# A change to a kernel

A Trainium2 kernel in raw Bass. Each change is traced through the code before it is run; then its result is given, and at the end why.

## The inputs

From the reference program:

~~~python
kernel_name = 'mk_flamingo_gated_d4_seqx_r8_c030b7'
~~~

The reference program's inputs, by name, type and shape:

~~~text
x: float32 [4, 256, 256]
ctx_512: float32 [4, 256, 64]
g_xattn: float32 [4]
g_ffn: float32 [4]
L0_xattn_W_k: float32 [64, 64]
L0_xattn_b_k: float32 [64]
L0_xattn_ln_gamma: float32 [256]
L0_xattn_ln_beta: float32 [256]
L0_ffn_gate_w: float32 [256, 8]
L0_ffn_gate_b: float32 [8]
L0_ffn_expert_w: float32 [8, 256, 256]
L0_ffn_expert_b: float32 [8, 256]
L1_xattn_Wq: float32 [256, 256]
L1_xattn_Wkv_expand: float32 [512, 64]
L1_xattn_Wout: float32 [256, 256]
L1_ffn_w_gate: float32 [1024, 256]
L1_ffn_w_up: float32 [1024, 256]
L1_ffn_w_down: float32 [256, 1024]
L2_xattn_Wq: float32 [64, 64]
L2_xattn_Wk: float32 [64, 64]
L2_xattn_gamma_raw: float32 []
L2_ffn_w12: float32 [8, 256, 256]
L2_ffn_w3: float32 [8, 256, 128]
L2_ffn_router_w: float32 [8, 256]
L2_ffn_expert_bias: float32 [8]
L2_ffn_sw1: float32 [1024, 256]
L2_ffn_sw2: float32 [1024, 256]
L2_ffn_sw3: float32 [256, 1024]
L3_ffn_W_router: float32 [8, 256]
L3_ffn_W_sgate: float32 [1, 256]
L3_ffn_Ws_gate_up: float32 [256, 1408]
L3_ffn_Ws_down: float32 [704, 256]
L3_ffn_We_gate_up: float32 [8, 256, 352]
L3_ffn_We_down: float32 [8, 176, 256]
~~~

## The kernel

This version passes the check below. Parts that the changes do not touch are left out, as marked.

~~~python
from contextlib import ExitStack
import concourse.bass as bass
from concourse import mybir
F32 = mybir.dt.float32
BF16 = mybir.dt.bfloat16
U32 = mybir.dt.uint32
ALU = mybir.AluOpType
ACT = mybir.ActivationFunctionType
X = mybir.AxisListType.X
P = 128
B, S, D, C = 4, 256, 256, 64
T = S // P
DC = D // P
W = T * D
E = 8
H_FFN = 1024
HC = H_FFN // P
# ... lines 18 to 20 left out
NH1, HD1 = 16, 16
NH3, KV3, HD3 = 32, 8, 8
G3 = NH3 // KV3
K1 = 6 * HD1
K3 = 6 * HD3
G1 = 4
M1 = G1 * (HD1 + 1)
QUAD, HALF = 32, 16
# ... lines 29 to 32 left out
BANK = 512
# ... lines 34 to 38 left out
class Signal:
    def __init__(self, sem, per=1, credit=0):
        self.sem, self.per, self.credit = sem, per, credit
    def count(self, n, k=None):
        return n * self.per + (self.per if k is None else k) + self.credit
    def free(self, n, k=0):
        return n * self.per + k + 1
class Fills:
    def __init__(self, filled, filled_before, slots, drained, drained_before, keys):
        self.filled, self.filled_before, self.slots = filled, filled_before, slots
# ... lines 49 to 53 left out
    def slot(self, i, key):
        return self.slots[self.place(i, key)]
    def drained(self, i, key):
        return self.banks_drained[self.place(i, key)]
    def empty(self, i, key):
        j, m = self.index[i, key], len(self.slots)
        return self.drained_before[j % m] + j // m
    def full(self, i, key):
        return self.filled_before + self.index[i, key] + 1
    def read(self, i, key):
        return self.empty(i, key) + 1
class Space:
    def __init__(self, tensor, at=0):
        self.tensor, self.at = tensor, at
    def take(self, n, dt=F32, parts=P):
        words = n if dt is F32 else (n + 1) // 2
        view = self.tensor[0:parts, self.at:self.at + words]
        self.at += words
        assert self.at <= self.tensor.shape[1], (self.at, self.tensor.shape)
        return view if dt is F32 else view.bitcast(dt)
def flamingo_gated(nc, x, ctx_512, g_xattn, g_ffn, W_k0, b_k0, ln_gamma, ln_beta, gate_w, gate_b, expert_w, expert_b,
                   Wq1, Wkv1, Wout1, w_gate, w_up, w_down, Wq2, Wk2, gamma_raw, w12, w3, router_w, expert_bias,
                   sw1, sw2, sw3, W_router, W_sgate, Ws_gate_up, Ws_down, We_gate_up, We_down, consts, out):
    with ExitStack() as ctx:
# ... lines 78 to 82 left out
        xs = sb("xs", [P, B, W])
# ... lines 84 to 86 left out
        ident, hadamard, iota8 = con[:, 0:P], con[:, P:2 * P], con[:, 4 * P:4 * P + E]
        conb = sb("conb", [P, 4 * P], BF16)
        identb, mask_q, mask_k, onesb = (conb[:, k * P:(k + 1) * P] for k in range(4))
        bias3 = sb("bias3", [P, E * D], BF16)
        small = Space(sb("small", [P, 1600]))
        graw, gt, gt0_half = small.take(8), small.take(8), small.take(1)
# ... lines 93 to 115 left out
        sp3 = Space(early)
# ... lines 117 to 137 left out
        def carve(*parts):
            made = []
            for s in range(2):
                sp = Space(arena[s])
                made.append([sp.take(*p) for p in parts])
            return [list(v) for v in zip(*made)]
        xn, xnT, cx, ctxT = carve((W,), (W,), (T * C,), (S, F32, C))
        base = (W + W + T * C + S,)
        _, kv0, kvT0, oT0, z0, e0 = carve(base, (T * C,), (S, F32, C), (S, F32, C), (T * S,), (T * S,))
        _, acc0, qkT, sim, work, th, aa = carve(base, (W,), (2 * S, F32, C), (T * S,), (T * S,), (T * S,), (T * S,))
        rexp = [shared[:, t * 2048:(t + 1) * 2048] for t in range(T)]
        _, qT1, kT1, nmax1, sh1, shT1, rec1 = carve(base, (NH1 * S, BF16), (NH1 * S, BF16), (T * NH1,),
# ... lines 150 to 152 left out
        ks1 = [sph.take(T * NH1 * (K1 + 2), BF16) for _ in range(2)]
        rest1 = [late[:, k * W:(k + 1) * W] for k in range(2)]
        sp1 = Space(late, 2 * W + 4 * C)
        vpad1 = [sp1.take(T * NH1 * M1) for _ in range(2)]
        xoT1 = [sp1.take(W) for _ in range(2)]
        pexp1 = [late[:, 12288 - (k + 1) * 768:12288 - k * 768] for k in range(2)]
# ... lines 159 to 171 stand in the diff
        sph = Space(shared)
        stacks3.append((sph.take(T * NH3 * 64, BF16), sph.take(T * KV3 * P, BF16)))
        stack3 = [stacks3[k] for k in (0, 0, 1, 0)]
        oT13 = [arena[s][:, base[0]:base[0] + 2 * BANK] for s in range(2)]
        _, xq, ha, hb, yqT = carve((2 * W,), (W, BF16), (T * H_FFN,), (T * H_FFN,), (T * H_FFN, BF16))
# ... lines 177 to 180 left out
        _, hsT2, hrT2 = carve(base, (HC * S,), (T * E * P,))
# ... lines 182 to 184 left out
        _, hsT3, hrT3 = carve(base, (SC3 * S,), (T * RC3 * P,))
# ... lines 186 to 195 left out
        filled = {g: sem("filled_" + g) for g in "ABC"}
        def sig(name, per=1, credit=0):
            return Signal(sem(name), per, credit)
        normed = {l: k * B for k, l in enumerate(("l0x", "l0f", "l1x", "l1f", "l2f", "l3x", "l3f"))}
        xn_ready = sig("xn_ready")
        cx_ready = {l: sig(f"{l}_cx_ready") for l in ("l0x", "l0f", "l1x")}
        l0_z_ready, l0_e_ready = sig("l0_z_ready"), sig("l0_e_ready")
        l0_pick_ready, rexp_free = sig("l0_pick_ready"), sig("rexp_free", T, 2)
        aa_ready, sim1_ready = sig("aa_ready"), sig("sim1_ready")
        q1_ready, k1_ready = ({l: sig(f"{l}_{n}") for l in ("l1x",)} for n in ("q1_ready", "k1_ready"))
        qparts_ready, kparts_ready = ({l: sig(f"{l}_{n}") for l in ("l1x", "l3x")}
# ... lines 207 to 215 stand in the diff
        lg3_ready, sc3_ready = sig("lg3_ready"), sig("sc3_ready")
        x_done = sig("x_done")
        with_credit = (rexp_free, pv_done["l1x"], pv_done["l3x"])
        counts, drains, loop_start = {g: 0 for g in "ABCV"}, [1] * 8, {}
        def plan(loop, turns, **groups):
            loop_start[loop] = list(drains)
            made = {}
            for g, (firsts, wide, keys) in groups.items():
                keys = keys if isinstance(keys, tuple) else (keys,) * turns
                keys = [(i, key) for i in range(turns) for key in keys[i]]
                made[g] = Fills(filled.get(g), counts[g], [psum[:, k * BANK:(k + wide) * BANK] for k in firsts],
                                [bank_drained[k] for k in firsts], [drains[k] for k in firsts], keys)
                counts[g] += len(keys)
                for j in range(len(keys)):
                    drains[firsts[j % len(firsts)]] += 1
            return made
        def streams(*stages):
            return [(k[0], s, *k[1:]) for stage in stages for s in range(2) for k in stage]
        pl = {}
        pl["prep0"] = plan("prep0", 1, A=([0, 1, 2], 1, [("w64",), ("xT", 0), ("xT", 1)]))
        pl["l0x"] = plan("l0x", TURNS, A=([0, 1, 2, 3, 4], 1, streams([("cT",)], [("kv",)], [("oT",)], [("sim",)], [("xT",)])))
        pl["l0f"] = plan("l0f", TURNS,
                         A=([6, 7], 1, streams([("gate",)], [("xT",)])),
                         B=([0, 1, 2, 3], 1, streams([("ex", t, k) for t in range(T) for k in range(E // 2)])),
                         C=([4, 5], 1, streams([("cT",)], [("qk",)], [("sim",)]) + [("AT", 0), ("AT", 1)]))
        pl["prep1"] = plan("prep1", 1, A=([0, 1, 2, 3], 1, [("wq",), ("wkv",), ("wout",)]))
        pl["l1x"] = plan("l1x", TURNS,
# ... lines 243 to 247 left out
                         B=([0, 2], 2, streams([("q",)], [("kv",)], [("sc", k) for k in range(NH1 // 2)])),
                         V=([6], 2, streams([("pv",)])))
        pl["prep1b"] = plan("prep1b", 1, A=([0, 1, 2, 3], 1, [("tern", w, k) for w in range(3) for k in range(2)]))
        pl["prep2a"] = plan("prep2a", 1, A=([0, 1, 2, 3], 1, [("sw", w, k) for w in range(3) for k in range(4)]))
        pl["l1f"] = plan("l1f", TURNS,
                         A=([6, 7], 1, streams([("qT",)], [("xT",)], [("yT", 0), ("yT", 1)], [("dn",)])),
                         B=([0, 1, 2, 3], 1, streams([(w, t, h) for t in range(T) for h in range(2) for w in "gu"])),
                         C=([4, 5], 1, streams([("hT", t, h) for t in range(T) for h in range(2)],
# ... lines 256 to 261 left out
        pl["l2f"] = plan("l2f", TURNS,
                         A=([6, 7], 1, (gated2(("xT", 0), ("xT", 1)), gated2())),
                         B=([0, 1, 2, 3], 1, streams([("sh", j) for j in range(HC)]
# ... lines 265 to 285 stand in the diff
            return f, wide, [(key, *place) for key, place in zip(column_keys(n), places)]
        FIRST_COLUMNS, FIRST_MAX = 10, 17
        def columns_beside(u):
            return [u - FIRST_COLUMNS] if 0 <= u - FIRST_COLUMNS < 6 else []
        def maxima_beside(u):
            n = 4 * HC - FIRST_MAX
            return range(max(0, u - FIRST_MAX) * 32 // n, max(0, u + 1 - FIRST_MAX) * 32 // n)
        pl["l3f"] = plan("l3f", TURNS,
# ... lines 294 to 296 left out
                         B=([0, 1, 2, 3], 1, streams([("sh", j) for j in range(SC3)]
                                                     + [("ro", t, k) for t in range(T) for k in range(E)])))
        def q3d(v, *dims):
            names = "abcd"[:len(dims)]
            return v.rearrange(f"p ({' '.join(names)}) -> p {' '.join(names)}", **dict(zip(names, dims)))
# ... lines 302 to 306 left out
        def _(sp):
# ... lines 308 to 338 left out
            sp.wait_ge(pl["l0f"]["B"].filled, pl["l0f"]["B"].full(TURNS - 1, ("ex", 1, T - 1, E // 2 - 1)))
            load(q3d(raw_sw[2], T, H_FFN), sw3.rearrange("(o p) i -> p o i", p=P), "sw3")
            f = pl["l1x"]["A"]
            for i in range(TURNS):
                for s in range(2):
                    sp.wait_ge(f.drained(i, ("shT", s)), f.read(i, ("shT", s)))
                    for r in range(2):
                        sp.dma_start(qT1[s][K1 + r:K1 + r + 1, :], shT1[s][r * NH1:(r + 1) * NH1, :])\
                          .then_inc(shift_in["l1x"].sem, 16)
            sp.wait_ge(pl["prep2a"]["A"].filled, pl["prep2a"]["A"].full(0, ("sw", 1, 3)))
            load(q3d(raw_w12, E * 2, D), w12.rearrange("e (h p) d -> p (e h) d", p=P), "w12")
            sp.wait_ge(pl["prep2a"]["A"].filled, pl["prep2a"]["A"].full(0, ("sw", 2, 3)))
# ... lines 351 to 354 left out
            sp.wait_ge(pl["l1f"]["A"].filled, pl["l1f"]["A"].full(TURNS - 1, ("dn", 1)))
            sp.wait_ge(pl["prep2b"]["A"].filled, pl["prep2b"]["A"].full(0, ("r",)))
            load(q3d(ws_gu, DC, 2 * H_S3), Ws_gate_up.rearrange("(c p) h -> p c h", p=P), "l3")
            load(q3d(ws_dn, SC3, D)[:, 0:SC3 - 1], Ws_down[0:(SC3 - 1) * P, :].rearrange("(j p) o -> p j o", p=P), "l3")
            load(q3d(ws_dn, SC3, D)[0:H_S3 - (SC3 - 1) * P, SC3 - 1], Ws_down[(SC3 - 1) * P:H_S3, :], "l3")
# ... lines 360 to 373 stand in the diff
                    n = 2 * i + s
                    sp.wait_ge(x_done.sem, x_done.count(n))
                    sp.dma_start(out_v[n], q3d(xs[:, n, :], T, D)).then_inc(stored, 16)
            sp.wait_ge(stored, 16 * B)
        @block.gpsimd
        def _(pool):
# ... lines 380 to 389 left out
            pool.partition_all_reduce(wsums, wsum, P, bass.bass_isa.ReduceOp.add).then_inc(wsum_ready, 1)
# ... lines 391 to 439 left out
                pool.wait_ge(xn_ready.sem, xn_ready.count(normed["l3x"] + n))
# ... lines 441 to 448 left out
                pool.drain().then_inc(qparts_ready["l3x"].sem, 1)
# ... lines 450 to 463 left out
                pool.drain().then_inc(kparts_ready["l3x"].sem, 1)
            def value_parts(n):
# ... lines 466 to 468 left out
                pool.drain().then_inc(v_ready.sem, 1)
# ... lines 470 to 481 left out
            f, _, parts = columns_of(0)
# ... lines 483 to 486 left out
            pads(stacks3[1])
            key_parts(2)
            query_parts(2)
# ... lines 490 to 496 stand in the diff
            def banks_free(loop):
                for k in range(8):
                    pe.wait_ge(bank_drained[k], loop_start[loop][k])
            def turn(f, i, key, blocks, idn, dt=F32):
                pe.wait_ge(f.drained(i, key), f.empty(i, key))
                v = f.slot(i, key)
                v = v if dt is F32 else v.bitcast(dt)
                if blocks[0][2].shape[1] < P:
                    own_instruction(pe)
                for parts, at, src in blocks:
                    k = src.shape[0]
                    last = pe.transpose(v[0:parts, at:at + k], src, idn[0:k, 0:k])
                last.then_inc(f.filled, 1)
# ... lines 510 to 516 left out
            def next_turned(f, i):
                for s in range(2):
                    pe.wait_ge(f.drained(i, ("xT", s)), f.read(i, ("xT", s)))
# ... lines 520 to 616 left out
            def attention(layer, i, turn_columns, score_max, n_max, nshift, sh, score_exp, values, n_exp, token_blocks,
# ... lines 618 to 623 left out
                def tokens(s):
                    fv = pl[layer]["V"]
# ... lines 626 to 664 left out
                    pe.wait_ge(ready["l1x"].sem, ready["l1x"].count(2 * i + s))
# ... lines 666 to 671 left out
            def max1(i, s, k):
                pe.wait_ge(fa.drained(i, ("max", s, k)), fa.empty(i, ("max", s, k)))
                v = fa.slot(i, ("max", s, k))
                t, heads, nk = (0, range(4 * k, 4 * k + 4), P) if k < 4 else (1, range(2 * k - 8, 2 * k - 6), S)
# ... lines 676 to 691 left out
            def values1(i, s, m):
                pv, p = pl["l1x"]["V"].slot(i, ("pv", s)), pexp1[m % 2]
# ... lines 694 to 730 left out
                    pe.wait_ge(cx_ready["l1x"].sem, cx_ready["l1x"].count(2 * i + s))
# ... lines 732 to 828 left out
            def logits(f, i, s, wT, n):
                pe.wait_ge(f.drained(i, ("gate", s)), f.empty(i, ("gate", s)))
# ... lines 831 to 836 left out
            def shared_up(f, i, s, j, rows, gate_at, up_at, w_g, w_u, width):
                pe.wait_ge(f.drained(i, ("sh", s, j)), f.empty(i, ("sh", s, j)))
                v = f.slot(i, ("sh", s, j))
                for half, wT, at in ((0, w_g, gate_at), (1, w_u, up_at)):
                    for c in range(DC):
# ... lines 842 to 872 stand in the diff
                                   kT3[n][r:r + K3, j * S:(j + 1) * S], start=True, stop=True)
                mm.then_inc(f.filled, 1)
            def beside2(u):
# ... lines 876 to 882 stand in the diff
                for s in range(2):
                    logits(fa, i, s, r2T, E)
                def turn_hidden(s):
                    for t in range(T):
                        pe.wait_ge(fb.drained(i, ("ro", s, t, E // 2 - 1)), fb.read(i, ("ro", s, t, E // 2 - 1)))
# ... lines 888 to 890 left out
                for s in range(2):
# ... lines 892 to 897 left out
                    for t in range(T):
                        for k in range(E // 2):
                            if i == TURNS - 1:
                                beside2((2 * s + 1) * HC + t * E // 2 + k)
                            pe.wait_ge(fb.drained(i, ("ro", s, t, k)), fb.empty(i, ("ro", s, t, k)))
                            v = fb.slot(i, ("ro", s, t, k))
                            for c in range(DC):
                                at = c * E * 2 * H_R2 + k * BANK
                                mm = pe.matmul(v, xnT[s][:, c * S + t * P:c * S + (t + 1) * P], w12T[:, at:at + BANK],
                                               start=(c == 0), stop=(c == DC - 1))
                            mm.then_inc(fb.filled, 1)
                for s in range(2):
# ... lines 910 to 916 stand in the diff
                    v = fa.slot(i, ("dn", s))
                    pe.wait_ge(fb.drained(i, ("sh", s, HC - 1)), fb.read(i, ("sh", s, HC - 1)))
                    pe.wait_ge(fa.drained(i, ("hrT", s, 1, 0)), fa.read(i, ("hrT", s, 1, 0)))
                    pe.wait_ge(fa.drained(i, ("hrT", s, 1, 1)), fa.read(i, ("hrT", s, 1, 1)))
# ... lines 921 to 929 left out
                    if s == 0 and i < TURNS - 1:
                        turn_next("l2f", i)
# ... lines 932 to 1011 stand in the diff
            fa, fb = pl["l3f"]["A"], pl["l3f"]["B"]
            pe.wait_ge(ld["l3"], 16 * 6)
            for i in range(TURNS):
                for s in range(2):
                    logits(fa, i, s, r3T, E + 1)
                def turn_hidden(s):
                    for t in range(T):
                        pe.wait_ge(fb.drained(i, ("ro", s, t, E - 1)), fb.read(i, ("ro", s, t, E - 1)))
# ... lines 1020 to 1022 left out
                for s in range(2):
# ... lines 1024 to 1027 left out
                    for t in range(T):
                        for e in range(E):
                            pe.wait_ge(fb.drained(i, ("ro", s, t, e)), fb.empty(i, ("ro", s, t, e)))
# ... lines 1031 to 1061 left out
        def _(act):
# ... lines 1063 to 1096 left out
            for i in range(TURNS):
# ... lines 1098 to 1109 left out
                for s in range(2):
                    n = 2 * i + s
                    act.wait_ge(l0_pick_ready.sem, l0_pick_ready.count(n))
                    for t in range(T):
                        act.wait_ge(rexp_free.sem, rexp_free.free(n, t))
                        for k in range(E // 2):
                            act.wait_ge(fb.filled, fb.full(i, ("ex", s, t, k)))
                            v = fb.slot(i, ("ex", s, t, k))
                            for a in range(2):
                                e = 2 * k + a
                                last = act.activation(rexp[t][:, e * D:(e + 1) * D], v[:, a * D:(a + 1) * D], ACT.Relu,
                                                      scale=pick[s][:, t, e:e + 1])
# ... lines 1122 to 1127 left out
            def first_parts(places, src, hd, at, n):
                step = 1 if n < 3 else 2
                heads = src.rearrange("p (h k) -> p h k", k=hd)
# ... lines 1131 to 1139 left out
            for i in range(TURNS):
# ... lines 1141 to 1145 left out
                    first_parts(qv, v, HD1, 5, 1).then_inc(q1_ready["l1x"].sem, 1)
# ... lines 1147 to 1154 left out
                    last.then_inc(k1_ready["l1x"].sem, 1)
# ... lines 1156 to 1160 left out
                for s in range(2):
                    for m in range(NH1 // 2):
# ... lines 1163 to 1166 left out
                        act.wait_ge(pv_done["l1x"].sem, pv_done["l1x"].free(2 * i + s, m))
                        act.activation(q3d(pexp1[m % 2], 2, S + P), q3d(v, 2, BANK)[:, :, 0:S + P], ACT.Exp,
                                       scale=HD1 ** -0.5).then_inc(fb.drained(i, ("sc", s, m)), 1)
# ... lines 1170 to 1199 left out
            def move_columns3(n, part):
                f, wide, parts = columns_of(n)
                key, which, p = parts[part]
# ... lines 1203 to 1211 left out
            for i in range(TURNS):
# ... lines 1213 to 1221 left out
                for s in range(2):
                    for j in range(HC):
# ... lines 1224 to 1226 left out
                        act.wait_ge(fb.filled, fb.full(i, ("sh", s, j)))
                        v = fb.slot(i, ("sh", s, j))
                        act.activation(sg2[fb.place(i, ("sh", s, j))], v[:, 0:S], ACT.Silu).then_inc(sg2_ready.sem, 1)
                    if s == 1:
                        move_hidden(0)
                    for t in range(T):
                        for k in range(E // 2):
# ... lines 1234 to 1238 left out
                            act.activation(q3d(sg2[fb.place(i, ("ro", s, t, k))], 2, H_R2),
                                           q3d(v, 2, 2 * H_R2)[:, :, 0:H_R2], ACT.Silu).then_inc(sg2_ready.sem, 1)
                if i < TURNS - 1:
                    move_next(fa, i)
                move_hidden(1)
# ... lines 1244 to 1256 stand in the diff
                            move(fb, 0, key, xnT[key[1]], lambda v: v[:, 0:W])
            fa, fb = pl["l3f"]["A"], pl["l3f"]["B"]
            for i in range(TURNS):
                for s in range(2):
# ... lines 1261 to 1264 left out
                    act.activation(c4[s], c3[s], ACT.Exp, scale=-1.0).then_inc(sc3_ready.sem, 1)
# ... lines 1266 to 1270 left out
                for s in range(2):
                    for j in range(SC3):
                        act.wait_ge(fb.filled, fb.full(i, ("sh", s, j)))
# ... lines 1274 to 1287 left out
        def _(dve):
# ... lines 1289 to 1316 left out
            def norm_x(batches):
                rows = x_rows(batches)
                statistics(rows)
                one_over_root(EPS)
                for s in range(2):
                    for t in range(T):
                        last = normalised(s * T + t, xn[s][:, t * D:(t + 1) * D], rows[s * T + t])
                    last.then_inc(xn_ready.sem, 1)
# ... lines 1325 to 1479 left out
            def maxima(layer, i, s, n_max, reduce, nmax, hi, lo, shT, between=None):
                f = pl[layer]["A"]
                for k in range(n_max):
                    dst, heads = reduce(k)
# ... lines 1484 to 1497 left out
                dve.tensor_copy(shT, v[0:shT.shape[0], 0:S // 2].bitcast(BF16)).then_inc(f.drained(i, ("shT", s)), 1)
# ... lines 1499 to 1501 left out
                dve.tensor_copy(oT13[s][0:rows, :], f.slot(i, ("pv", s))[0:rows, :]).then_inc(f.drained(i, ("pv", s)), 1)
# ... lines 1503 to 1518 left out
            for i in range(TURNS):
# ... lines 1520 to 1527 left out
                    dve.wait_ge(q1_ready["l1x"].sem, q1_ready["l1x"].count(n))
# ... lines 1529 to 1533 left out
                    dve.wait_ge(k1_ready["l1x"].sem, k1_ready["l1x"].count(n))
# ... lines 1535 to 1539 left out
                        .then_inc(kparts_ready["l1x"].sem, 1)
# ... lines 1541 to 1546 left out
                for s in range(2):
                    turned_keys("l1x", i, s, 4, K1 + 2, kT1)
                    def reduce1(k):
                        nm = q3d(nmax1[s], T, NH1)
# ... lines 1551 to 1559 left out
                    sh = sh1[s].rearrange("p (t r h) -> p t r h", t=T, r=2)
# ... lines 1561 to 1603 left out
            def feed_forward1(i, last):
# ... lines 1605 to 1669 left out
                for s in range(2):
                    n = 2 * i + s
                    dve.scalar_tensor_tensor(xs[:, n, :], adj[:, n, :], keep_a, xs[:, n, :], ALU.mult, ALU.add)
                dve.drain()
            for i in range(TURNS - 1):
# ... lines 1675 to 1690 stand in the diff
                dve.drain()
                for t in range(T):
# ... lines 1693 to 1708 stand in the diff
                    dve.tensor_scalar(cw[s], lg[s], 1.0, None, ALU.add)
                    dve.drain()
                    dve.reciprocal(cw[s], cw[s])
                    dve.drain()
                    dve.tensor_tensor(lg[s], cw[s], ebias.unsqueeze(1).broadcast_to([P, T, E]), ALU.add)
# ... lines 1714 to 1727 left out
                for s in range(2):
                    n = 2 * i + s
                    for j in range(HC):
                        if i == TURNS - 1:
                            beside2(2 * s * HC + j)
                        dve.wait_ge(fb.filled, fb.full(i, ("sh", s, j)))
                        v = fb.slot(i, ("sh", s, j))
                        dve.wait_ge(sg2_ready.sem, sg2_ready.count(n, j + 1))
                        dve.tensor_tensor(hsT2[s][:, j * S:(j + 1) * S], v[:, S:2 * S], sg2[fb.place(i, ("sh", s, j))],
                                          ALU.mult).then_inc(fb.drained(i, ("sh", s, j)), 1)
                    for t in range(T):
                        if s == 1:
                            dve.wait_ge(fa.filled, fa.full(i, ("hrT", 0, t, 1)))
                        for k in range(E // 2):
# ... lines 1742 to 1745 left out
                            dve.wait_ge(sg2_ready.sem, sg2_ready.count(n, HC + t * E // 2 + k + 1))
# ... lines 1747 to 1749 left out
                                                                v[:, (2 * a + 1) * H_R2:(2 * a + 2) * H_R2], cw[s][:, t, e:e + 1],
                                                                sg[:, a * H_R2:(a + 1) * H_R2], ALU.mult, ALU.mult)
                            last.then_inc(fb.drained(i, ("ro", s, t, k)), 1)
# ... lines 1753 to 1804 stand in the diff
                    dve.wait_ge(fa.filled, fa.full(i, ("gate", s)))
                    v = fa.slot(i, ("gate", s))
                    v = q3d(v[:, 0:T * (E + 1)], T, E + 1)
# ... lines 1808 to 1810 left out
                    dve.tensor_reduce(c1[s], lg[s], X, ALU.max, negate=True).then_inc(lg3_ready.sem, 1)
# ... lines 1812 to 1863 left out
def kernel(**inputs):
# ... lines 1865 to 1879 left out
    row = _np.arange(P)
# ... lines 1881 to 1887 left out
~~~

## The check

Each version is built for the chip and then run in the instruction-level simulator with its race detector on. The run must end, and the outputs must be finite and agree with the reference within bounds. A version can fail by a data race, a semaphore race, a deadlock, NaN or inf, wrong values, a read of memory that it has not written, or a refusal by the build. The simulator fills memory that was never written with NaN and refuses most reads of bytes that still belong to an earlier tile.

## Change 1, to the kernel above

~~~diff
--- before.py
+++ after.py
@@ -159,13 +159,14 @@
         sp3 = Space(late)
         res3 = sp3.take(W)
         pexp3 = [sp3.take(2 * BANK) for _ in range(4)]
-        oT3 = [sp3.take(2 * BANK) for _ in range(2)]
+        oT3 = [sp3.take(BANK) for _ in range(2)]
+        rec3 = sp3.take(T * NH3 // 2)
         columns3 = [(adj[:].rearrange("p b k -> p (b k)"), bias3[:, :])]
         for at in (arena[0][:, base[0]:base[0] + 3072], arena[1][:, base[0]:base[0] + 3072], sp3.take(3072)):
             columns3.append((at[:, 0:2048], at[:, 2048:3072].bitcast(BF16)))
         qT3, kT3 = [q.bitcast(BF16) for q, k in columns3], [k for q, k in columns3]
-        _, _, vpad3, nmax3, sh3, shT3, rec3 = carve(base, (HC * S + T * E * P,), (T * KV3 * QUAD,), (T * NH3,),
-                                                    (T * 2 * NH3, BF16), (S, BF16, 2 * NH3), (T * NH3,))
+        _, _, vpad3, nmax3, sh3, shT3 = carve(base, (HC * S + T * E * P,), (T * KV3 * QUAD,), (T * NH3,),
+                                              (T * 2 * NH3, BF16), (2 * S, BF16, NH3))
         sph = Space(shared, 3072)
         stacks3 = [(sph.take(T * NH3 * 64, BF16), sph.take(T * KV3 * P, BF16))]
         split3 = sph.take(W)
@@ -207,9 +208,10 @@
                                       for n in ("qparts_ready", "kparts_ready"))
         vpad_ready = sem("vpad_ready")
         shift_ready = {l: sig(f"{l}_shift_ready") for l in ("l1x", "l3x")}
-        shift_in = {"l1x": sig("l1x_shift_in", 32), "l3x": sig("l3x_shift_in", 64)}
+        shift_in = {"l1x": sig("l1x_shift_in", 32)}
+        shift_in3 = [sig(f"l3x_shift_in{b}", 64) for b in range(2)]
         v_ready, tok_ready = sig("l3x_v_ready"), sig("l3x_tok_ready")
-        pv_done = {"l1x": sig("l1x_pv_done", NH1 // 2, 2), "l3x": sig("l3x_pv_done", KV3, 2)}
+        pv_done = {"l1x": sig("l1x_pv_done", NH1 // 2, 2), "l3x": sig("l3x_pv_done", KV3 // 2, 2)}
         xq_ready, y_ready = sig("xq_ready"), sig("y_ready", T)
         yq_ready = sig("yq_ready", T)
         sg2_ready, sg3_ready = sig("sg2_ready", HC + T * E // 2), sig("sg3_ready", SC3 + T * E)
@@ -265,21 +267,26 @@
                                                      + [("ro", t, k) for t in range(T) for k in range(E // 2)])))
         def column_keys(n):
             return [("col", n, part) for part in range(6 if n < 2 else 3)]
-        def max_keys(n):
-            return [("max", n, k) for k in range(32)] + [("shT", n)]
-        def score_keys(n):
+        UNITS = 2 * B
+        def max_keys(w):
+            return [("max", w, k) for k in range(16)]
+        def score_keys(w):
             made = []
-            for m in range(NH3 // 2):
-                made += [("sc", n, m)] + [key for at, key in inserts3[n] if at == m]
+            for m in range(8):
+                made += [("sc", w, m)] + [key for at, key in inserts3[w] if at == m]
             return made
-        inserts3 = [[(at, ("col", 2, part)) for part, at in enumerate((10, 12, 14))],
-                    [(at, ("col", 3, part)) for part, at in enumerate((4, 6, 8))], [], [(5, ("xT", 0)), (8, ("xT", 1))]]
-        pl["l3p"] = plan("l3p", 1, C=([4, 5], 1, column_keys(0) + max_keys(0) + column_keys(1)))
-        pl["l3x"] = plan("l3x", 1, A=([4, 5], 1, [key for n in range(1, B) for key in max_keys(n)]),
-                         B=([0, 2], 2, [key for n in range(B) for key in score_keys(n)]),
-                         V=([6], 2, [(name, n) for n in range(B) for name in ("pv", "tok")]))
-        def fills3(n):
-            return pl["l3p"]["C"] if n == 0 else pl["l3x"]["A"]
+        inserts3 = [[(6, ("col", 2, 0))], [(2, ("col", 2, 1)), (5, ("col", 2, 2))],
+                    [(2, ("col", 3, 0)), (5, ("col", 3, 1))], [(2, ("col", 3, 2))], [], [], [],
+                    [(4, ("xT", 0)), (6, ("xT", 1))]]
+        pl["l3p"] = plan("l3p", 1, C=([4, 5], 1, column_keys(0) + max_keys(0) + max_keys(1) + [("shT", 0), ("shT", 1)]
+                                      + column_keys(1)))
+        pl["l3x"] = plan("l3x", 1, A=([4, 5], 1, [key for w in range(2, UNITS) for key in max_keys(w) + [("shT", w)]]),
+                         B=([0, 2], 2, [key for w in range(UNITS) for key in score_keys(w)]),
+                         V=([6, 7], 1, [(name, w) for w in range(UNITS) for name in ("pv", "tok")]))
+        def fills3(w):
+            return pl["l3p"]["C"] if w < 2 else pl["l3x"]["A"]
+        def score_tile(w, k):
+            return k // 8, 4 * (w % 2) + k % 8 // 2, k % 2
         def columns_of(n):
             f, wide = (pl["l3p"]["C"], 1) if n < 2 else (pl["l3x"]["B"], 2)
             places = [(0, p) for p in range(4 // wide)] + [(1, p) for p in range(2 // wide)]
@@ -360,14 +367,15 @@
             for c in range(DC):
                 load(q3d(we_gu, DC, E, 2 * H_R3)[:, c], We_gate_up.rearrange("e (c p) h -> c p e h", p=P)[c], "l3")
             load(q3d(we_dn, RC3, D), We_down.rearrange("e i o -> (e i) o").rearrange("(j p) o -> p j o", p=P), "l3")
-            for n in range(B):
-                f = fills3(n)
-                sp.wait_ge(f.drained(0, ("shT", n)), f.read(0, ("shT", n)))
+            for w in range(UNITS):
+                f, n, b = fills3(w), w // 2, w % 2
+                sp.wait_ge(f.drained(0, ("shT", w)), f.read(0, ("shT", w)))
                 for r in range(2):
                     for par in range(2):
-                        row, src = 64 * par + K3 + r, (2 * r + par) * (NH3 // 2)
-                        sp.dma_start(qT3[n][row:row + 1, :], shT3[n % 2][src:src + NH3 // 2, :])\
-                          .then_inc(shift_in["l3x"].sem, 16)
+                        row, src = 64 * par + K3 + r, (2 * r + par) * (NH3 // 4)
+                        sp.dma_start(qT3[n][row:row + 1, b * 8 * S:(b + 1) * 8 * S],
+                                     shT3[n % 2][src:src + NH3 // 4, b * S:(b + 1) * S])\
+                          .then_inc(shift_in3[b].sem, 16)
             out_v = out.rearrange("b (t p) d -> b p t d", p=P)
             for i in range(TURNS):
                 for s in range(2):
@@ -490,7 +498,7 @@
             key_parts(3)
             query_parts(3)
             for n in range(2, B):
-                pool.wait_ge(pv_done["l3x"].sem, pv_done["l3x"].count(n - 2))
+                pool.wait_ge(pv_done["l3x"].sem, pv_done["l3x"].count(2 * n - 3))
                 value_parts(n)
         @block.tensor
         def _(pe):
@@ -842,31 +850,38 @@
                         mm = pe.matmul(v[0:rows, half * S:(half + 1) * S], wT[:, c * width + at:c * width + at + rows],
                                        xnT[s][:, c * S:(c + 1) * S], start=(c == 0), stop=(c == DC - 1))
                 mm.then_inc(f.filled, 1)
-            def turn_columns3(n, part):
+            def turn_columns3(n, part, between=None):
                 f, wide, parts = columns_of(n)
                 key, which, p = parts[part]
                 ready = (qparts_ready, kparts_ready)[which]["l3x"]
                 pe.wait_ge(ready.sem, ready.count(n))
                 heads = (NH3 // 2, KV3)[which]
-                turn(f, 0, key, [(P, j * S + t * P, stack3[n][which][:, (t * heads + 4 * wide * p + j) * P:
-                                                                     (t * heads + 4 * wide * p + j + 1) * P])
-                                 for j in range(4 * wide) for t in range(T)], identb, BF16)
+                pe.wait_ge(f.drained(0, key), f.empty(0, key))
+                v = f.slot(0, key).bitcast(BF16)
+                for j in range(4 * wide):
+                    if j == 4:
+                        between()
+                    for t in range(T):
+                        at = (t * heads + 4 * wide * p + j) * P
+                        last = pe.transpose(v[:, j * S + t * P:j * S + (t + 1) * P], stack3[n][which][:, at:at + P], identb)
+                last.then_inc(f.filled, 1)
             def columns_turned3(n):
                 f, _, parts = columns_of(n)
                 for key, _, _ in parts[-2:]:
                     pe.wait_ge(f.drained(0, key), f.read(0, key))
-            def shift3(n):
-                f, s = fills3(n), n % 2
-                pe.wait_ge(shift_ready["l3x"].sem, shift_ready["l3x"].count(n))
-                turn(f, 0, ("shT", n), [(2 * NH3, t * P, sh3[s][:, t * 2 * NH3:(t + 1) * 2 * NH3]) for t in range(T)],
+            def shift3(w):
+                f, s, b = fills3(w), w // 2 % 2, w % 2
+                pe.wait_ge(shift_ready["l3x"].sem, shift_ready["l3x"].count(w))
+                turn(f, 0, ("shT", w), [(NH3, t * P, sh3[s][:, (T * b + t) * NH3:(T * b + t + 1) * NH3]) for t in range(T)],
                      identb, BF16)
-            def max3(n, k):
-                f = fills3(n)
-                if k == 0:
+            def max3(w, k):
+                f, n = fills3(w), w // 2
+                if w % 2 == 0 and k == 0:
                     columns_turned3(n)
-                pe.wait_ge(f.drained(0, ("max", n, k)), f.empty(0, ("max", n, k)))
-                v = f.slot(0, ("max", n, k))
-                t, j, r = k // 16, k % 16 // 2, 64 * (k % 2)
+                pe.wait_ge(f.drained(0, ("max", w, k)), f.empty(0, ("max", w, k)))
+                v = f.slot(0, ("max", w, k))
+                t, j, par = score_tile(w, k)
+                r = 64 * par
                 for a in range(2):
                     hh = 2 * j + a
                     mm = pe.matmul(v[:, a * S:(a + 1) * S], qT3[n][r:r + K3, hh * S + t * P:hh * S + (t + 1) * P],
@@ -876,7 +891,7 @@
                 for part in columns_beside(u):
                     turn_columns3(0, part)
                 for k in maxima_beside(u):
-                    max3(0, k)
+                    max3(k // 16, k % 16)
             banks_free("l2f")
             fa, fb = pl["l2f"]["A"], pl["l2f"]["B"]
             for i in range(TURNS):
@@ -910,7 +925,8 @@
                     if s == 1:
                         turn_hidden(1)
                         if i == TURNS - 1:
-                            shift3(0)
+                            for w in range(2):
+                                shift3(w)
                             for part in range(len(column_keys(1))):
                                 turn_columns3(1, part)
                     pe.wait_ge(fa.drained(i, ("dn", s)), fa.empty(i, ("dn", s)))
@@ -932,80 +948,79 @@
                 if i < TURNS - 1:
                     next_turned(fa, i)
             fb, fv = pl["l3x"]["B"], pl["l3x"]["V"]
-            def slot3(n):
-                b, l, u, jj = n // 8, n // 4 % 2, n // 2 % 2, n % 2
-                return 4 * b + 2 * jj + l, u
-            def exp3(n, m):
-                pe.wait_ge(fb.drained(0, ("sc", n, m)), fb.empty(0, ("sc", n, m)))
-                v = fb.slot(0, ("sc", n, m))
-                j, u = slot3(m)
+            def slot3(w, m):
+                l, u, jj = m // 4, m // 2 % 2, m % 2
+                return 4 * (w % 2) + 2 * jj + l, u
+            def exp3(w, m):
+                pe.wait_ge(fb.drained(0, ("sc", w, m)), fb.empty(0, ("sc", w, m)))
+                v, n = fb.slot(0, ("sc", w, m)), w // 2
+                j, u = slot3(w, m)
                 for par in range(2):
                     r = 64 * par
                     mm = pe.matmul(v[:, par * BANK:(par + 1) * BANK], kT3[n][r:r + K3 + 2, j * S + u * P:j * S + (u + 1) * P],
                                    qT3[n][r:r + K3 + 2, 2 * j * S:(2 * j + 2) * S], start=True, stop=True)
                 mm.then_inc(fb.filled, 1)
-            def values3(n, k):
-                pv = fv.slot(0, ("pv", n))
+            def values3(w, k):
+                pv = fv.slot(0, ("pv", w))
                 for par in range(2):
                     for m in (2 * k, 2 * k + 1):
-                        j, u = slot3(m)
-                        b, c = j // 4, 2 * par + m % 2
-                        mm = pe.matmul(pv[c * QUAD:(c + 1) * QUAD, b * BANK:(b + 1) * BANK],
-                                       vpad3[n % 2][:, (u * KV3 + j) * QUAD:(u * KV3 + j + 1) * QUAD],
+                        j, u = slot3(w, m)
+                        c = 2 * par + m % 2
+                        mm = pe.matmul(pv[c * QUAD:(c + 1) * QUAD, :],
+                                       vpad3[w // 2 % 2][:, (u * KV3 + j) * QUAD:(u * KV3 + j + 1) * QUAD],
                                        pexp3[m % 4][:, par * BANK:(par + 1) * BANK],
-                                       start=(k % 4 == 0), stop=(k % 4 == 3))
+                                       start=(k == 0), stop=(k == 3))
                 return mm
-            def tokens3(n):
-                pe.wait_ge(fv.drained(0, ("tok", n)), fv.empty(0, ("tok", n)))
-                v = fv.slot(0, ("tok", n))
+            def tokens3(w):
+                pe.wait_ge(fv.drained(0, ("pv", w)), fv.read(0, ("pv", w)))
+                pe.wait_ge(fv.drained(0, ("tok", w)), fv.empty(0, ("tok", w)))
+                v = fv.slot(0, ("tok", w))
                 for t in range(T):
-                    for b in range(2):
-                        for a in range(2):
-                            at = b * BANK + a * S + t * P
-                            last = pe.transpose(v[:, t * BANK + (2 * b + a) * P:t * BANK + (2 * b + a + 1) * P],
-                                                oT3[n % 2][:, at:at + P], ident)
+                    for a in range(2):
+                        last = pe.transpose(v[:, (2 * t + a) * P:(2 * t + a + 1) * P],
+                                            oT3[w % 2][:, a * S + t * P:a * S + (t + 1) * P], ident)
                 last.then_inc(tok_ready.sem, 1)
-            def exponentials3(n, maxes):
+            def exponentials3(w, maxes):
                 def some(at):
-                    for k in maxes[at * len(maxes) // 36:(at + 1) * len(maxes) // 36]:
-                        max3(n + 1, k)
-                def inserted(m):
-                    for at, key in inserts3[n]:
+                    for k in maxes[at * len(maxes) // 20:(at + 1) * len(maxes) // 20]:
+                        max3(w + 2, k)
+                def inserted(m, between):
+                    for at, key in inserts3[w]:
                         if at == m and key[0] == "col":
-                            turn_columns3(*key[1:])
+                            turn_columns3(*key[1:], between)
                         elif at == m:
                             s = key[1]
                             pe.wait_ge(xn_ready.sem, xn_ready.count(normed["l3f"] + s))
                             turn_x(fb, 0, s, key, xn[s])
-                pe.wait_ge(shift_in["l3x"].sem, shift_in["l3x"].count(n))
-                for k in range(KV3 + 1):
-                    for e in range(2):
-                        if k < KV3:
-                            exp3(n, 2 * k + e)
-                            inserted(2 * k + e)
-                        some(4 * k + e)
+                pe.wait_ge(shift_in3[w % 2].sem, shift_in3[w % 2].count(w // 2))
+                for k in range(5):
+                    for h in range(2):
+                        if k < 4:
+                            exp3(w, 2 * k + h)
+                        some(4 * k + 2 * h)
+                        if k < 4:
+                            inserted(2 * k + h, lambda: some(4 * k + 2 * h + 1))
+                        if not any(at == 2 * k + h and key[0] == "col" for at, key in inserts3[w]):
+                            some(4 * k + 2 * h + 1)
                     if k == 0:
-                        pe.wait_ge(fv.drained(0, ("pv", n)), fv.empty(0, ("pv", n)))
-                        pe.wait_ge(v_ready.sem, v_ready.count(n))
+                        pe.wait_ge(fv.drained(0, ("pv", w)), fv.empty(0, ("pv", w)))
+                        pe.wait_ge(v_ready.sem, v_ready.count(w // 2))
                     else:
                         for m in (2 * k - 2, 2 * k - 1):
-                            pe.wait_ge(fb.drained(0, ("sc", n, m)), fb.read(0, ("sc", n, m)))
-                    some(4 * k + 2)
-                    if k > 0:
-                        values3(n, k - 1).then_inc(pv_done["l3x"].sem, 1)
-                    some(4 * k + 3)
+                            pe.wait_ge(fb.drained(0, ("sc", w, m)), fb.read(0, ("sc", w, m)))
+                        values3(w, k - 1).then_inc(pv_done["l3x"].sem, 1)
             banks_free("l3x")
             LEAD = 4
             for k in range(LEAD):
-                max3(1, k)
-            for n in range(B):
-                exponentials3(n, range(LEAD, 32) if n + 1 < B else [])
-                if n + 1 < B:
-                    shift3(n + 1)
-                if n + 2 < B:
+                max3(2, k)
+            for w in range(UNITS):
+                exponentials3(w, range(LEAD, 16) if w + 2 < UNITS else [])
+                if w + 2 < UNITS:
+                    shift3(w + 2)
+                if w + 3 < UNITS:
                     for k in range(LEAD):
-                        max3(n + 2, k)
-                tokens3(n)
+                        max3(w + 3, k)
+                tokens3(w)
             for s in range(2):
                 pe.wait_ge(fb.drained(0, ("xT", s)), fb.read(0, ("xT", s)))
             banks_free("l3f")
@@ -1244,13 +1259,13 @@
             for part in range(len(column_keys(1))):
                 move_columns3(1, part)
             fb = pl["l3x"]["B"]
-            for n in range(B):
-                for m in range(NH3 // 2):
-                    act.wait_ge(fb.filled, fb.full(0, ("sc", n, m)))
-                    v = fb.slot(0, ("sc", n, m))
-                    act.wait_ge(pv_done["l3x"].sem, pv_done["l3x"].free(n, m // 2))
-                    act.activation(pexp3[m % 4], v, ACT.Exp, scale=HD3 ** -0.5).then_inc(fb.drained(0, ("sc", n, m)), 1)
-                    for at, key in inserts3[n]:
+            for w in range(UNITS):
+                for m in range(8):
+                    act.wait_ge(fb.filled, fb.full(0, ("sc", w, m)))
+                    v = fb.slot(0, ("sc", w, m))
+                    act.wait_ge(pv_done["l3x"].sem, pv_done["l3x"].free(w, m // 2))
+                    act.activation(pexp3[m % 4], v, ACT.Exp, scale=HD3 ** -0.5).then_inc(fb.drained(0, ("sc", w, m)), 1)
+                    for at, key in inserts3[w]:
                         if at == m and key[0] == "col":
                             move_columns3(*key[1:])
                         elif at == m:
@@ -1675,16 +1690,17 @@
                 feed_forward1(i, False)
             feed_forward1(TURNS - 1, True)
             fa, fb = pl["l2f"]["A"], pl["l2f"]["B"]
-            def maximum3(n, k):
-                f, s = fills3(n), n % 2
-                j, par = k % 16 // 2, k % 2
-                nm = q3d(nmax3[s], T, NH3)[:, k // 16].rearrange("p (j a u) -> p j a u", a=2, u=2)[:, j, :, par]
-                dve.wait_ge(f.filled, f.full(0, ("max", n, k)))
-                dve.tensor_reduce(nm, q3d(f.slot(0, ("max", n, k)), 2, S), X, ALU.max, negate=True)\
-                   .then_inc(f.drained(0, ("max", n, k)), 1)
-            def shift_rows3(n):
-                s = n % 2
-                nm, sh = q3d(nmax3[s], T, NH3), sh3[s].rearrange("p (t r u h) -> p t r u h", t=T, r=2, u=2)
+            def maximum3(w, k):
+                f, s = fills3(w), w // 2 % 2
+                t, j, par = score_tile(w, k)
+                nm = q3d(nmax3[s], T, NH3)[:, t].rearrange("p (j a u) -> p j a u", a=2, u=2)[:, j, :, par]
+                dve.wait_ge(f.filled, f.full(0, ("max", w, k)))
+                dve.tensor_reduce(nm, q3d(f.slot(0, ("max", w, k)), 2, S), X, ALU.max, negate=True)\
+                   .then_inc(f.drained(0, ("max", w, k)), 1)
+            def shift_rows3(w):
+                s, b = w // 2 % 2, w % 2
+                nm = q3d(nmax3[s], T, NH3)[:, :, b * 16:(b + 1) * 16]
+                sh = sh3[s].rearrange("p (b t r u h) -> p b t r u h", b=2, t=T, r=2, u=2)[:, b]
                 dve.drain()
                 for t in range(T):
                     dve.tensor_copy(sh[:, t, 0], nm[:, t].rearrange("p (h u) -> p u h", u=2))
@@ -1693,16 +1709,17 @@
                     last = dve.tensor_tensor(sh[:, t, 1], nm[:, t].rearrange("p (h u) -> p u h", u=2), sh[:, t, 0],
                                              ALU.subtract)
                 last.then_inc(shift_ready["l3x"].sem, 1)
-            def shift_turned3(n):
-                f = fills3(n)
-                dve.wait_ge(f.filled, f.full(0, ("shT", n)))
-                v = f.slot(0, ("shT", n))
-                dve.tensor_copy(shT3[n % 2], v[0:2 * NH3, 0:S // 2].bitcast(BF16)).then_inc(f.drained(0, ("shT", n)), 1)
+            def shift_turned3(w):
+                f, b = fills3(w), w % 2
+                dve.wait_ge(f.filled, f.full(0, ("shT", w)))
+                v = f.slot(0, ("shT", w))
+                dve.tensor_copy(shT3[w // 2 % 2][:, b * S:(b + 1) * S], v[0:NH3, 0:S // 2].bitcast(BF16))\
+                   .then_inc(f.drained(0, ("shT", w)), 1)
             def beside2(u):
                 if u == 4:
                     norm_x(range(2))
                 for k in maxima_beside(u):
-                    maximum3(0, k)
+                    maximum3(k // 16, k % 16)
             for i in range(TURNS):
                 for s in range(2):
                     dve.wait_ge(fa.drained(i, ("gate", s)), fa.read(i, ("gate", s)))
@@ -1753,52 +1770,54 @@
                 if i < TURNS - 1:
                     norm_next(i)
                 else:
-                    shift_rows3(0)
+                    for w in range(2):
+                        shift_rows3(w)
                 for s in range(2):
                     dve.wait_ge(fa.filled, fa.full(i, ("dn", s)))
                     n, v = 2 * i + s, fa.slot(i, ("dn", s))
                     dve.scalar_tensor_tensor(xs[:, n, :], v, gt[:, 6:7], xs[:, n, :], ALU.mult, ALU.add)\
                        .then_inc(fa.drained(i, ("dn", s)), 1)
                     if i == TURNS - 1 and s == 0:
-                        shift_turned3(0)
-                dve.drain()
-            def sums3(n):
+                        for w in range(2):
+                            shift_turned3(w)
+                dve.drain()
+            def sums3(w):
                 f = pl["l3x"]["V"]
-                dve.wait_ge(pv_done["l3x"].sem, pv_done["l3x"].count(n))
-                dve.tensor_copy(oT3[n % 2], f.slot(0, ("pv", n))).then_inc(f.drained(0, ("pv", n)), 1)
-            def results3(n):
-                f, s = pl["l3x"]["V"], n % 2
-                dve.wait_ge(tok_ready.sem, tok_ready.count(n))
+                dve.wait_ge(pv_done["l3x"].sem, pv_done["l3x"].count(w))
+                dve.tensor_copy(oT3[w % 2], f.slot(0, ("pv", w))).then_inc(f.drained(0, ("pv", w)), 1)
+            def results3(w):
+                f, n, b = pl["l3x"]["V"], w // 2, w % 2
+                v = f.slot(0, ("tok", w)).rearrange("p (t g n k) -> p t n g k", t=T, g=G3, k=HALF)
+                r = rec3.rearrange("p (t n g) -> p t n g", t=T, g=G3)
+                o = q3d(res3, T, D)[:, :, b * P:(b + 1) * P]
+                dve.wait_ge(tok_ready.sem, tok_ready.count(w))
                 for t in range(T):
-                    v = f.slot(0, ("tok", n))[:, t * BANK:(t + 1) * BANK].rearrange("p (b g n k) -> p b n g k", b=2, g=G3, k=HALF)
-                    r = rec3[s][:, t * NH3:(t + 1) * NH3].rearrange("p (b n g) -> p b n g", b=2, g=G3)
-                    o = res3[:, t * D:(t + 1) * D].rearrange("p (b n g k) -> p b n g k", b=2, g=G3, k=HD3)
-                    dve.reciprocal(r, v[:, :, :, :, HD3])
-                    dve.drain()
-                    for b in range(2):
-                        last = dve.tensor_tensor(o[:, b], v[:, b, :, :, 0:HD3],
-                                                 r[:, b].unsqueeze(3).broadcast_to([P, KV3 // 2, G3, HD3]), ALU.mult)
-                last.then_inc(f.drained(0, ("tok", n)), 1)
-                dve.drain()
-                dve.scalar_tensor_tensor(xs[:, n, :], res3, gt[:, 3:4], xs[:, n, :], ALU.mult, ALU.add)
+                    dve.reciprocal(r[:, t], v[:, t, :, :, HD3])
+                dve.drain()
+                for t in range(T):
+                    last = dve.tensor_tensor(o[:, t].rearrange("p (n g k) -> p n g k", g=G3, k=HD3), v[:, t, :, :, 0:HD3],
+                                             r[:, t].unsqueeze(3).broadcast_to([P, KV3 // 2, G3, HD3]), ALU.mult)
+                last.then_inc(f.drained(0, ("tok", w)), 1)
+                dve.drain()
+                x = q3d(xs[:, n, :], T, D)[:, :, b * P:(b + 1) * P]
+                dve.scalar_tensor_tensor(x, o, gt[:, 3:4], x, ALU.mult, ALU.add)
                 dve.drain()
             dve.wait_ge(qparts_ready["l3x"].sem, qparts_ready["l3x"].count(1))
             norm_x(range(2, 4))
-            for n in range(1, B):
-                for k in range(32):
-                    maximum3(n, k)
-                    if k == 3 and n >= 2:
-                        results3(n - 2)
-                if n == 3:
-                    dve.wait_ge(qparts_ready["l3x"].sem, qparts_ready["l3x"].count(3))
-                    norm_x(range(2))
-                shift_rows3(n)
-                sums3(n - 1)
-                shift_turned3(n)
-            for n in range(B - 2, B):
-                if n == B - 1:
-                    sums3(n)
-                results3(n)
+            for w in range(2, UNITS):
+                for k in range(16):
+                    maximum3(w, k)
+                    if k == 3 and w >= 3:
+                        results3(w - 3)
+                shift_rows3(w)
+                sums3(w - 2)
+                shift_turned3(w)
+            results3(UNITS - 3)
+            dve.wait_ge(qparts_ready["l3x"].sem, qparts_ready["l3x"].count(3))
+            norm_x(range(2))
+            for w in range(UNITS - 2, UNITS):
+                sums3(w)
+                results3(w)
             fa, fb = pl["l3f"]["A"], pl["l3f"]["B"]
             for i in range(TURNS):
                 for s in range(2):
~~~

### Trace

1. The hunks in order.
 - Layout: `oT3` halves to BANK words, `rec3` moves from a per-stream carve to one 32-word block in `late`, and `shT3` becomes (2*S, BF16, 32 partitions).
 - Signals: `shift_in["l3x"]` is split into `shift_in3[0..1]`, 64 each; `pv_done["l3x"]` per goes 8 to 4.
 - Plans: units w=0..7 (batch w//2, half b=w%2); 16 maxima per unit; V becomes banks 6 and 7, one wide.
 - SP: the DMA is split by half. Pool: the wait becomes `count(2 * n - 3)`.
 - PE: `turn_columns3` gains `between`; `shift3`, `max3`, `exp3`, `values3`, `tokens3`, `exponentials3` and the main loop go by w.
 - ACT: loop by w. DVE: `maximum3`, `shift_rows3`, `shift_turned3`, `sums3`, `results3` and the loop.

2. Space. Old `late` use: two `oT3` of 1024 words. New: two of 512 plus 32, which is smaller. `columns3` starts at 512+4096+1024+32=5664 and takes 3072, ending at 8736, below the old end. The arena carve loses 64 words of `rec3`; `shT3` goes from S bf16 (128 words) to 2S (256 words). Net growth is 64 words per arena, or 256 bytes, if 128 was counted before and `rec3` was T*NH3=64: 128+64=192 becomes 256. The arena size is unseen, and `take` asserts; the growth is small.

3. `between` default. `turn_columns3(n, part, between=None)` calls `between()` when `j == 4`. The loop is `range(4 * wide)`. Calls without `between` are `turn_columns3(0, part)` and `turn_columns3(1, part)`; for n<2, wide=1, so j runs 0..3 and None is never called. For n=2,3 wide=2, j reaches 7, and the insert passes the lambda. Closed.

4. The lambda calls `some(4 * k + 2 * h + 1)` at once inside the same k and h, so the late binding reads the current values. `some(at)` takes `maxes[at*12//20:(at+1)*12//20]`; at runs 0..19 (k=4,h=1 gives 18 and 19). With a column insert the odd call happens inside; otherwise afterwards. At most one column stands per m. All 12 are issued once.

5. A max inside a transpose: does another matmul between transposes into the same B bank spoil them? The max goes to A banks 4 and 5, and the transposes to banks 0-3, so no shared bank. `max3(w+2,0)` calls `columns_turned3` when w is odd-paired, but k=0 is always issued in LEAD, never in `some`. The old `turn` called `own_instruction` only for sources narrower than P; these are P wide.

6. Column order against maxima. LEAD issues `max3(2,0..3)` before w=0 (n=1 columns, done in l3p). After w=0 come `shift3(2)` and `max3(3,..)`; after w=1, `shift3(3)` and `max3(4,..)`, which needs the columns of n=2: parts at w=0 m=6, w=1 m=2 and m=5. `columns_turned3(2)` waits on the last two, parts 1 and 2. B fills are drained in order by ACT, so part 0 was drained too. n=3: w=2 m=2 and 5, w=3 m=2; used by `max3(6,0)` after w=3. All three are issued.

7. A's fill order. The plan lists per w: 16 max, then shT. Issue: max(2,0..3); w=0: max(2,4..15), shT2, max(3,0..3); w=1: max(3,4..15), shT3, and so on. At w=5: max(7,4..15), shT7. `w + 3 < UNITS` holds to w=4, giving max(7,0..3). The order matches. The l3p order: columns 0, max 0, max 1, shT0, shT1, columns 1; PE: beside2 over k 0..31 as `(k//16, k%16)`, then `shift3(0)`, `shift3(1)`, then columns of n=1. Matches.

8. l3p slot reuse. With [4,5], 6+32=38, shT0 on index 38 (bank 4), shT1 on 39 (bank 5), col 1 part 0 on 40. `col(1,0)` waits for the drain of shT0 by DVE's `shift_turned3(0)`, issued after the `dn` of s=0. On PE, is the `dn` of s=0 filled before `shift3`? The visible order puts `if s == 1: turn_hidden(1); shift3; columns` before `dn` of s=1, so `dn` s=0 precedes. DVE waits `dn` 0, then `shT` 0 and 1. No cycle: `col(1,0)` waits for DVE, and DVE does not need `dn` 1 before that. `shift3` waits for `shift_ready`, issued by `shift_rows3` before the dn loop.

9. `score_tile(w,k)`: t=k//8, j=4b+(k%8)//2, par=k%2. The j of 8 per unit is b*4..b*4+3, and hh=2j+a in 8b..8b+7. `nm` writes heads p = 4j+2a+par, hence 16b..16b+15. `shift_rows3` takes `nm[:, :, b*16:(b+1)*16]`. Consistent. Shape: `sh3` T*2*NH3=128 = (b 2)(t 2)(r 2)(u 2)(h 8). `sh[:, t, 0]` is [P,u,h], and the input "(h u) -> p u h" of 16 gives u 2, h 8. Matches.

10. `shift3`: source `sh3[s][:, (T*b+t)*NH3 : +NH3]`, 32 columns for (b,t), row order (r u h). Output parts NH3=32, at t*P, `ident[0:128]`. `blocks[0][2].shape[1]` is 32 <P, so `own_instruction` runs. `shift_turned3` copies [0:32, 0:128 words] as bf16 256 into `shT3[:, b*S:(b+1)*S]`. The DMA's `src=(2r+par)*8`, 8 rows of S, to a row with `b*8*S` wide 8*S: hh=8b+h. `qT3` row hh*S. Sizes 2048 each. Consistent.

11. DMA semaphores. Per unit 4 DMAs × 16 = 64, one semaphore per b. Could w and w+2 mix on one? The PE wait for w=0 is `shift_in3[0].count(0)`=64. The DMAs of w=2 need shT(2) drained, issued by PE after `exponentials3(0)`, which waited for 64. So w=2's increments follow. w=1 uses the other semaphore. Clean.

12. `sh3`/`shT3`/`nmax3` reuse across batches. `shT3[s]` half b is rewritten at w+4: the PE waited for `shift_in3` of w before issuing shT(w+4) (after exponentials3(w+2)), so the DMA reads are done. `nmax3` and `sh3` are rewritten by DVE at w+4: `sh3` was read by PE's shift3(w), whose shT(w) DVE waited on in `shift_turned3(w)`. Good.

13. `qT3` rows K3+r: max3 reads only rows r..r+K3, so the DMA rows are disjoint. Are old contents of those rows from column moves written by ACT later? The half-b DMA writes rows 48, 49, 112, 113 while ACT's `move_columns3` writes the same tensor; whether the moved rows cover 48-63 is in left-out lines. For w the DMA follows shT(w), which follows max of w, which follows `columns_turned3(n)`, so the moves are already complete. For w odd the columns were waited at w even. Good.

14. pv banks. V keys alternate pv, tok over [6,7]: pv(w) on index 2w, bank 6; tok(w) on 2w+1, bank 7. PE writes pv(w) at k=1 of w after `fv.drained(pv w) >= empty`, i.e. pv(w-1) copied by `sums3(w-1)`. Starts: each quadrant c = 2*par + m%2, m in (2k,2k+1), `start=(k==0)`, `stop=(k==3)`. In `slot3`, l=m//4, u=m//2%2, jj=m%2; j=4b+2jj+l. For one c, k=0..3 sum (l,u) = (0,0),(0,1),(1,0),(1,1), with distinct j in one quadrant.

15. Does summing over l mix heads? vpad is QUAD=32 wide, and j indexes vpad per KV head; l=0 and l=1 land on the two HALF=16 halves of the quadrant through zero padding, as "(g n k)" suggests. Before, b=j//4 picked the bank, c=2par+m%2 and start k%4==0, the same sums. exp3's columns are `2*j*S:(2*j+2)*S`, 512 = a × S. Rows of pv: (par, jj, l, k); the n index = par? The next step checks.

16. tokens: columns per t: `(2t+a)*P`, then P rows. `results3` reads "(t g n k)", with G3=4, so (g 4)(n 4)(k 16)=256: flat index a*128+par*64+jj*32+l*16+k. So g=(a,par)=2a+par and n=(jj,l)=2jj+l. Head 4j+2a+par has j=4b+n and g=2a+par. Matches. `o` is channels b*128 + (n g k) = n*32+g*8+k, head 16b+4n+g. Matches. `r` is [P,t,n,g] with T*4*4=32 words, and the output of `v[:, t, :, :, HD3]` is [P,n,g].

17. DVE order: `reciprocal` for both t, drain, then multiply, then `drain`, then the update of `xs`. `rec3` and `res3` are shared across units; the closing `dve.drain()` orders the next one. `x` and `o` are [P,2,128] views, fine.

18. `tokens3` waits pv(w) read, then tok(w) empty (results3(w-1)). Deadlock check. PE: at w, exponentials3(w) requires pv(w-1) drained, `sums3(w-1)`. DVE loop at W: 16 maxima of W, with results3(W-3) after k=3, shift_rows3(W), sums3(W-2), shift_turned3(W).
 PE after exponentials(0): shift3(2), max(3,0..3), tokens3(0). DVE W=2: maxima 2, sums3(0) (pv 0 done), shT 2. tokens3(0) proceeds. max(3,2..3) need A slots freed: max(3,0) index 17, two banks, waits on earlier ones drained; shT2 by DVE after sums3(0). Good.
 PE w=1: max(3,4): DVE W=3 k=3 then results3(0) needs tok 0, issued. exponentials(1) needs pv(0) drained, done. tokens3(1): needs sums3(1) in W=3, which follows maxima 3 and shift rows; tok(0) drained by results3(0). Good.
 w=5: max(7,·), DVE W=7 results3(4): tokens3(4) issued earlier. sums3(5), shT7. tokens3(5) then; results3(5); PE w=6: pv(5) drained. tokens3(6) waits sums3(6) after results3(5) and the norm. PE w=7 k=0 needs pv(6) drained: `sums3(6)` follows `norm_x(range(2))`, reading qparts(3), from Pool.

19. xT inserts on w=7 m=4, 6 wait for xn_ready l3f, produced by that `norm_x` before sums3(6); tokens3(6) already needs it. But norm_x(range(2)) reads xs batches 0 and 1: results3(0..3) done. It rewrites `xn`, whose earlier readers are Pool's query parts (qparts count 3). Fine.

20. tok and oT3 reuse: `oT3[w%2]` rewritten by sums3(w+2) after pv(w+2), issued by PE after tokens3(w). pv_done increments sit on matmuls issued after those transposes, and the Trainium skill (TensorE page) states matmuls complete in program order. Good.

21. `pv_done` per 4, credit 2: ACT waits `free(w, m//2)` = 4w+m//2+1 with credit 2: pexp3[m%4] holds pairs (k parity), previous use is value 4w+k-1 in global count, so k_global+1-2 increments suffice; whether the credit is pre-incremented is set in left-out lines through `with_credit`, unchanged. `sums3` count(w)=4w+4+2. Pool waits `count(2n-3)`, n=2: count(1), units 0 and 1 finished, before vpad3[0] is rewritten; n=3: count(3). Right. v_ready for w//2=2 at w=4: Pool needs units 0 and 1. No cycle.

22. PSUM banks 6 and 7: `banks_free("l3x")` waits for all banks' `loop_start`. The l3x plan counts drains on 6 and 7 8 each: pv 8, tok 8, each incremented once. l3f's `banks_free` matches. Does any earlier wait count on V two wide? Only l1x.

23. Overlap of new `late` words: `oT3`, `rec3` and `res3` come before `columns3[4th]`. Its place moves from 512+4096+2048=6656 to 5664, against l2f-time users of `late` or `sg`/hidden buffers in left-out lines. Batch 3's stacks turn into `columns3[3+1]`, written only in l3x; old users of `late` words 5664-6655 would be l1x/l2f work, finished before l3x; old `oT3` stood there. The ending 8736 also frees words, so nothing grows into l3 weights.

24. `columns3` index: qT3 list is [adj, arena0, arena1, sp3]; arena 0 and 1 slices end at base+3072, and `vpad3` starts at base+HC*S+T*E*P=base+4096. No overlap with grown `shT3`.

25. Weighing. No fault stands. The riskiest new access is the PE writing pv(w) in bank 6 while DVE still copies pv(w-1); it closes on `pe.wait_ge(fv.drained(0, ("pv", w)), fv.empty(0, ("pv", w)))`. Next is the arena growth of 64 words, whose total is not printed. The forecast is a pass.

Verdict before the run: it passes the check (chance of passing: 77 in 100).

### Result

The version passed the check. It also gave the right result on a Trainium2 chip.

## Why change 1 passed

A near version failed with a semaphore race:

~~~text
SemaphoreRace: PE (I-3579) waits for semaphore $152 l3x_shift_in >= 64, which can be met by SP (I-113) (incremented it to 16), SP (I-114) (incremented it to 32), SP (I-115) (incremented it to 48), SP (I-116) (incremented it to 64) and also by SP (I-118) (incremented it to 80), SP (I-119) (incremented it to 96), SP (I-120) (incremented it to 112), SP (I-121) (incremented it to 128): on hardware the wait may pass after either.
~~~

From that version to this one:

~~~diff
--- before.py
+++ after.py
@@ -209,5 +209,6 @@
         vpad_ready = sem("vpad_ready")
         shift_ready = {l: sig(f"{l}_shift_ready") for l in ("l1x", "l3x")}
-        shift_in = {"l1x": sig("l1x_shift_in", 32), "l3x": sig("l3x_shift_in", 64)}
+        shift_in = {"l1x": sig("l1x_shift_in", 32)}
+        shift_in3 = [sig(f"l3x_shift_in{b}", 64) for b in range(2)]
         v_ready, tok_ready = sig("l3x_v_ready"), sig("l3x_tok_ready")
         pv_done = {"l1x": sig("l1x_pv_done", NH1 // 2, 2), "l3x": sig("l3x_pv_done", KV3 // 2, 2)}
@@ -375,5 +376,5 @@
                         sp.dma_start(qT3[n][row:row + 1, b * 8 * S:(b + 1) * 8 * S],
                                      shT3[n % 2][src:src + NH3 // 4, b * S:(b + 1) * S])\
-                          .then_inc(shift_in["l3x"].sem, 16)
+                          .then_inc(shift_in3[b].sem, 16)
             out_v = out.rearrange("b (t p) d -> b p t d", p=P)
             for i in range(TURNS):
@@ -992,5 +993,5 @@
                             pe.wait_ge(xn_ready.sem, xn_ready.count(normed["l3f"] + s))
                             turn_x(fb, 0, s, key, xn[s])
-                pe.wait_ge(shift_in["l3x"].sem, shift_in["l3x"].count(w))
+                pe.wait_ge(shift_in3[w % 2].sem, shift_in3[w % 2].count(w // 2))
                 for k in range(5):
                     for h in range(2):
~~~

The easiest place to break is the DMA of the shift rows into `qT3`. Units 0 and 1 are both turned before the l3x loop, and afterwards `shift3(w + 2)` stands right after `exponentials3(w, ...)`. The SP loop waits only for `f.read(0, ("shT", w))`, so the four DMAs of units w and w+1 can be in flight together.

The near version put both on one semaphore. Its message says so: PE's wait `l3x_shift_in >= 64` can be met by I-113 to I-116 and also by I-118 to I-121, likely units 0 and 1. By the Trainium skill (DMA page) one DMA's engine increments finish independently, so with two DMAs on one semaphore a count can be filled by the later one.

Here `shift_in3[b]` gives each half its own semaphore. Its next user is unit w+2. Those DMAs need shT(w+2), which PE turns only after `shift_in3[w % 2].count(w // 2)` has been met, so no foreign increment can satisfy that wait. The rule comes from the message and that page.

In the kernel before the change one semaphore sufficed, because `shift3(n + 1)` followed `exponentials3(n, ...)`, whose wait for batch n came first.

The trace in hindsight. The forecast was right. Step 11 decided it: each semaphore's next user, w+2, is held behind the wait for w. It did not spell out that w and w+1 overlap, which is why one semaphore fails.

False words: step 5, "when w is odd-paired": `w % 2 == 0` makes `max3(w+2, 0)` check columns for even w. Step 10, "`ident[0:128]`": the code passes `identb`. Step 23, "`columns3[3+1]`": the list has four entries, so batch 3 uses `columns3[3]`.

Steps 2, 13, 15, 21 and 23 leaned on left-out lines: the arena size, moved rows, the padding in `vpad3`, the credit, and older users of `late`. The pass settles these for the build and simulator, and the chip run gave the right result.

To carry over. When a change lets two batches of DMAs be in flight before the first is waited for, and that wait counts the first batch alone, check that each in-flight batch has its own semaphore and that the next batch on it can be issued only after the earlier wait has passed or after the increments that this wait counts.
